# A change to a kernel

A Trainium2 kernel in Tile for eight cores. Each change is traced through the code before it is run; then its result is given, and at the end why.

## The inputs

From the reference program:

~~~python
kernel_name = 'mk_prb_d1_jaxref_r8_a4035f'
~~~

The reference program's inputs, by name, type and shape, before any split over the cores:

~~~text
L0_attn_hidden_states: bfloat16 [16, 256, 128]
L0_attn_Wq: bfloat16 [128, 128]
L0_attn_bq: bfloat16 [128]
L0_attn_Wk: bfloat16 [128, 128]
L0_attn_bk: bfloat16 [128]
L0_attn_Wv: bfloat16 [128, 128]
L0_attn_bv: bfloat16 [128]
L0_ffn_norm1_w: bfloat16 [128]
L0_ffn_norm2_w: bfloat16 [128]
L0_ffn_Wq: bfloat16 [128, 128]
L0_ffn_Wdkv: bfloat16 [64, 128]
L0_ffn_Wuk: bfloat16 [128, 64]
L0_ffn_Wuv: bfloat16 [128, 64]
L0_ffn_Wo: bfloat16 [128, 128]
L0_ffn_ln_g: bfloat16 [64]
L0_ffn_ln_b: bfloat16 [64]
L0_ffn_gate_w: bfloat16 [4, 128]
L0_ffn_gate_b: bfloat16 [4]
L0_ffn_W1: bfloat16 [4, 512, 128]
L0_ffn_b1: bfloat16 [4, 512]
L0_ffn_W2: bfloat16 [4, 128, 512]
L0_ffn_b2: bfloat16 [4, 128]
~~~

## The kernel

This version passes the check below.

~~~python
import ml_dtypes
import numpy as np
from concourse import bass, mybir
from concourse.libnrt import (
    CoreAddress,
    get_dma_mask_from_physical,
    logical_to_physical_core_id,
)
F32 = mybir.dt.float32
BF16 = mybir.dt.bfloat16
ACT = mybir.ActivationFunctionType
ALU = mybir.AluOpType
AX = mybir.AxisListType
ENG = mybir.EngineType
SAFE = 70.0
def input_shard_spec():
    return {"L0_attn_hidden_states": (("core_a", "core_b", "hbm"), None, None)}
def _consts():
    p = np.arange(128)
    ident = np.eye(128)
    rot = np.zeros((128, 128))
    for h in range(16):
        for d in range(4):
            rot[8 * h + d + 4, 8 * h + d] = -1.0
            rot[8 * h + d, 8 * h + d + 4] = 1.0
    jm = np.zeros((128, 4))
    jm[p, (p // 8) % 4] = 1.0
    ho = np.zeros((128, 16))
    ho[p, p // 8] = 1.0
    a = np.concatenate([ident, rot, jm, ho, np.ones((128, 1))], axis=1)
    freq = 1.0 / 10000.0 ** ((p % 4) / 4.0)
    ang = freq[:, None] * np.arange(256)[None, :]
    avg = np.zeros((128, 128))
    avg[p, p // 2] = 0.25
    row0 = np.zeros((128, 128))
    row0[0] = 1.0
    b = np.concatenate([np.cos(ang), np.sin(ang), avg, row0], axis=1)
    key = np.arange(256)[None, None, :]
    qry = 2 * p[:, None, None] + np.arange(2)[None, :, None]
    c = np.where(key <= qry, 0.0, -1e30).reshape(128, 512)
    return [t.astype(ml_dtypes.bfloat16) for t in (a, b, c)]
def kernel(tc, ins, outs):
    nc = tc.nc
    I = {k.replace("L0_", ""): v for k, v in ins.items()}
    out = outs[0]
    x_in = I["attn_hidden_states"]
    ca_np, cb_np, cc_np = _consts()
    ca_d = nc.inline_tensor(ca_np)
    cb_d = nc.inline_tensor(cb_np)
    cc_d = nc.inline_tensor(cc_np)
    v, s, g_, t_ = nc.vector, nc.scalar, nc.gpsimd, nc.tensor
    with (
        tc.sbuf_pool(name="sb", bufs=1) as sb,
        tc.psum_pool(name="psS", bufs=2) as psS,
        tc.psum_pool(name="psO", bufs=1) as psO,
        tc.psum_pool(name="psA", bufs=3) as psA,
    ):
        def T(shape, dt, name):
            return sb.tile(shape, dt, name=name)
        def R(shape, dt, name, bufs=2):
            return sb.tile(shape, dt, name=name, tag=name, bufs=bufs)
        def PA(shape, dt=F32):
            return psA.tile(shape, dt, name="pa", tag="pa")
        def PO(shape=(128, 2, 16, 9)):
            return psO.tile(list(shape), F32, name="po", tag="po")
        def PSS(shape, dt=F32):
            return psS.tile(shape, dt, name="S", tag="S")
        x = T([128, 4, 128], BF16, "x")
        nc.sync.dma_start(
            out=x[:].rearrange("p (b a) d -> p b (a d)", a=2), in_=x_in.rearrange("b (p a) d -> p b (a d)", a=2)
        )
        ca = T([128, ca_np.shape[1]], BF16, "ca")
        s.dma_start(out=ca[:], in_=ca_d[:, :])
        ident, IR = ca[:, 0:128], ca[:, 0:256]
        jmask, hones, one1 = ca[:, 256:260], ca[:, 260:276], ca[:, 276:277]
        cols = T([128, 4], BF16, "cols")
        def column(eng, k, nm, n=128):
            eng.dma_start(out=cols[0:n, k : k + 1], in_=I[nm].rearrange("(p o) -> p o", o=1))
        column(nc.sync, 0, "ffn_norm1_w")
        wdkv = T([64, 128], BF16, "wdkv")
        nc.sync.dma_start(out=wdkv[:], in_=I["ffn_Wdkv"][:, :])
        wq_f = T([128, 128], BF16, "wq_f")
        s.dma_start(out=wq_f[:], in_=I["ffn_Wq"][:, :])
        mhalf = T([128, 4], F32, "mhalf")
        v.memset(mhalf[:], -0.5)
        warm = T([128, 1], F32, "warm")
        s.activation(warm[:], mhalf[:, 0:1], ACT.Exp)
        cb = T([128, cb_np.shape[1]], BF16, "cb")
        nc.sync.dma_start(out=cb[:], in_=cb_d[:, :])
        cs = cb[:, 0:512].rearrange("p (a t) -> p a t", a=2)
        avg, row0 = cb[:, 512:640], cb[:, 640:768]
        column(g_, 2, "ffn_ln_g", 64)
        column(g_, 3, "ffn_ln_b", 64)
        wukv = T([128, 2, 64], BF16, "wukv")
        nc.sync.dma_start(out=wukv[:, 0, :], in_=I["ffn_Wuk"][:, :])
        nc.sync.dma_start(out=wukv[:, 1, :], in_=I["ffn_Wuv"][:, :])
        gw = T([4, 128], BF16, "gw")
        nc.sync.dma_start(out=gw[:], in_=I["ffn_gate_w"][:, :])
        column(nc.sync, 1, "ffn_norm2_w")
        wo = T([128, 128], BF16, "wo")
        nc.sync.dma_start(out=wo[:], in_=I["ffn_Wo"][:, :])
        wqkv = T([128, 384], BF16, "wqkv")
        brow = T([128, 384], BF16, "brow")
        v.memset(brow[:], 0.0)
        for k, c in enumerate("qkv"):
            nc.sync.dma_start(out=wqkv[:, 128 * k : 128 * k + 128], in_=I["attn_W" + c][:, :])
        for k, c in enumerate("qkv"):
            nc.sync.dma_start(out=brow[0:1, 128 * k : 128 * k + 128], in_=I["attn_b" + c].rearrange("(o p) -> o p", o=1))
        w1T = T([128, 4, 512], BF16, "w1T")
        nc.sync.dma_start_transpose(out=w1T[:].rearrange("p e h -> p (e h)").unsqueeze(1), in_=I["ffn_W1"].rearrange("e h d -> (e h) d"))
        w2T = T([128, 4, 512], BF16, "w2T")
        nc.sync.dma_start_transpose(out=w2T[:], in_=I["ffn_W2"].rearrange("e d h -> (e d) h"))
        gb = T([128, 4], BF16, "gb")
        nc.sync.dma_start(out=gb[:], in_=I["ffn_gate_b"].rearrange("(o p) -> o p", o=1).to_broadcast([128, 4]))
        b1 = T([128, 512], BF16, "b1")
        v.memset(b1[:], 0.0)
        nc.sync.dma_start(out=b1[0:4, :], in_=I["ffn_b1"][:, :])
        b2 = T([128, 128], BF16, "b2")
        v.memset(b2[:], 0.0)
        nc.sync.dma_start(out=b2[0:4, :], in_=I["ffn_b2"][:, :])
        cm = T([128, 2, 256], BF16, "cm")
        nc.sync.dma_start(out=cm[:].rearrange("p a c -> p (a c)"), in_=cc_d[:, :])
        tie = T([128, 2, 4], F32, "tie")
        for e in range(4):
            v.memset(tie[:, :, e], 4.0 - e)
        vx = T([128, 4, 16, 9], BF16, "vx")
        g_.memset(vx[:], 1.0)
        oh16 = T([128, 2, 2, 128], BF16, "oh16")
        v.memset(oh16[:], 0.0)
        ones = T([128, 128], BF16, "ones")
        v.memset(ones[:], 1.0)
        P1z = [T([128, 2, 4, 256], BF16, f"P1z{n}") for n in range(4)]
        for n in range(4):
            if n < 2:
                v.memset(P1z[n][:, :, :, 0:128], 0.0)
        bad = T([128, 1], BF16, "bad")
        v.memset(bad[:], 0.0)
        colf = T([128, 4], F32, "colf")
        xn16 = T([128, 4, 128], BF16, "xn16")
        h116 = T([128, 4, 128], BF16, "h116")
        nmr = T([128, 4], F32, "nmr")
        hT = T([128, 512], BF16, "hT")
        xT = T([128, 512], BF16, "xT")
        xrT = T([128, 512], BF16, "xrT")
        mv = T([128, 4, 2], F32, "mv")
        ve = T([128, 2, 4], F32, "ve")
        rr = T([128, 2, 4], F32, "rr")
        rstd, rh = rr[:, 0, :], rr[:, 1, :]
        def ln_stats(b):
            s2 = slice(2 * b, 2 * b + 2)
            sts = []
            for i in (2 * b, 2 * b + 1):
                sts.append(R([128, 6], F32, "st", 4))
                v.bn_stats(sts[-1][:], x[:, i, :])
            for k, i in enumerate((2 * b, 2 * b + 1)):
                v.bn_aggr(mv[:, i, :], sts[k][:])
            v.tensor_scalar(ve[:, 1, s2], mv[:, s2, 1], 1.0 + 1e-6, 1e-11, ALU.mult, ALU.add)
            g_.tensor_tensor(rh[:, s2], ve[:, 1, s2], mhalf[:, 0:2], ALU.pow)
        def ln_rstd():
            v.tensor_scalar(ve[:, 0, :], mv[:, :, 1], 1e-5, None, ALU.add)
            g_.tensor_tensor(rstd, ve[:, 0, :], mhalf[:], ALU.pow)
        def ln_h(b):
            pt = PA([128, 256], BF16)
            for k, i in enumerate((2 * b, 2 * b + 1)):
                v.tensor_scalar(h116[:, i, :], x[:, i, :], mv[:, i, 0:1], rh[:, i : i + 1], ALU.subtract, ALU.mult)
                t_.transpose(pt[:, 128 * k : 128 * k + 128], h116[:, i, :], ident)
            dst = hT[:, 256 * b : 256 * b + 256].rearrange("p (c a) -> p a c", a=2)
            src = pt[:].rearrange("p (a c) -> p a c", a=2)
            s.copy(dst, src)
        wqT = T([128, 256], BF16, "wqT")
        wdT = T([128, 64], BF16, "wdT")
        wkvT = T([64, 384], BF16, "wkvT")
        def mla_weights_q():
            p = PA([128, 64])
            t_.matmul(p[:], wdkv[:], ident[0:64, 0:64], start=True, stop=True)
            s.activation(wdT[:], p[:], ACT.Copy, scale=colf[:, 0:1])
            p = PA([128, 256])
            t_.matmul(p[:], wq_f[:], IR, start=True, stop=True)
            s.activation(wqT[:], p[:], ACT.Copy, scale=colf[:, 0:1])
        def mla_weights_kv():
            p = PA([64, 384])
            t_.matmul(p[:, 0:256], wukv[:, 0, :], IR, start=True, stop=True)
            t_.matmul(p[:, 256:384], wukv[:, 1, :], ident, start=True, stop=True)
            s.copy(wkvT[:], p[:])
        qT = T([128, 4, 512], BF16, "qT")
        qra = T([128, 512], BF16, "qra")
        kT = T([128, 512], BF16, "kT")
        latT = T([64, 512], BF16, "latT")
        lat = T([128, 4, 64], BF16, "lat")
        mvl = T([128, 4, 2], F32, "mvl")
        rl = T([128, 4], F32, "rl")
        jmf = T([128, 4], F32, "jmf")
        pzs, pqs, pts, pvs, pks, pxs = {}, {}, {}, {}, {}, {}
        def mla_z(b):
            s2 = slice(2 * b, 2 * b + 2)
            pz = pzs[b] = PO([128, 2, 64]) if b == 0 else PA([128, 2, 64])
            for k in range(2):
                i = 2 * b + k
                t_.matmul(pz[:, k, :], hT[:, 128 * i : 128 * i + 128], wdT[:], start=True, stop=True)
        def mla_zstats(b):
            s2 = slice(2 * b, 2 * b + 2)
            pz = pzs[b]
            sts = [R([128, 6], F32, "st", 4) for k in range(2)]
            for k in range(2):
                v.bn_stats(sts[k][:], pz[:, k, :])
            for k in range(2):
                v.bn_aggr(mvl[:, 2 * b + k, :], sts[k][:])
            tm2 = R([128, 2], F32, "tm2")
            v.tensor_scalar(tm2[:], mvl[:, s2, 1], 1e-5, None, ALU.add)
            g_.tensor_tensor(rl[:, s2], tm2[:], mhalf[:, 0:2], ALU.pow)
        def mla_q(b):
            sl = slice(256 * b, 256 * b + 256)
            pq = PSS([128, 2, 256])
            for k in range(2):
                t_.matmul(pq[:, k, :], wqT[:, 128 * k : 128 * k + 128], hT[:, sl], start=True, stop=True)
            pqs[b] = pq
        def mla_qrope(b):
            sl = slice(256 * b, 256 * b + 256)
            qc = R([128, 2, 256], BF16, "qc")
            v.tensor_tensor(qc[:], pqs[b][:], cs, ALU.mult)
            v.tensor_tensor(qra[:, sl], qc[:, 0, :], qc[:, 1, :], ALU.add)
        def mla_qmask(b):
            sl = slice(256 * b, 256 * b + 256)
            for j in range(4):
                v.tensor_scalar(qT[:, j, sl], qra[:, sl], jmask[:, j : j + 1], None, ALU.mult)
        def mla_lat(b):
            sl = slice(256 * b, 256 * b + 256)
            pt = PA([64, 2, 128], BF16)
            for k in range(2):
                i = 2 * b + k
                v.tensor_scalar(lat[:, i, :], pzs[b][:, k, :], mvl[:, i, 0:1], rl[:, i : i + 1], ALU.subtract, ALU.mult)
                t_.transpose(pt[:, k, :], lat[:, i, :], ident)
            pts[b] = pt
        def mla_latT(b):
            sl = slice(256 * b, 256 * b + 256)
            pt = pts[b]
            s.activation(latT[:, sl], pt[:].rearrange("p a c -> p (a c)"), ACT.Identity, bias=colf[0:64, 3:4], scale=colf[0:64, 2:3])
        def mla_kv(b):
            s2 = slice(2 * b, 2 * b + 2)
            sl = slice(256 * b, 256 * b + 256)
            pk = PA([128, 2, 256])
            for k in range(2):
                t_.matmul(pk[:, k, :], wkvT[:, 128 * k : 128 * k + 128], latT[:, sl], start=True, stop=True)
            pv = PA([128, 2, 128])
            for k in range(2):
                i = 2 * b + k
                t_.matmul(pv[:, k, :], latT[:, 128 * i : 128 * i + 128], wkvT[:, 256:384], start=True, stop=True)
            pks[b], pvs[b] = pk, pv
        def mla_krope(b):
            sl = slice(256 * b, 256 * b + 256)
            kc = R([128, 2, 256], BF16, "qc")
            v.tensor_tensor(kc[:], pks[b][:], cs, ALU.mult)
            v.tensor_tensor(kT[:, sl], kc[:, 0, :], kc[:, 1, :], ALU.add)
        def mla_v(b):
            s2 = slice(2 * b, 2 * b + 2)
            pv = pvs[b]
            s.copy(
                vx[:, s2, :, 0:8].rearrange("p a h d -> p (a h) d"),
                pv[:].rearrange("p a (h d) -> p (a h) d", d=8),
            )
        sqk = T([128, 2, 512], BF16, "sqk")
        mqk = T([16, 2], F32, "mqk")
        flag = T([1, 1], mybir.dt.int32, "flag")
        def bound_square(n):
            src = (qra, kT)[n]
            g_.tensor_tensor(sqk[:, n, :], src[:], src[:], ALU.mult)
        def bound_max(n):
            p = PA([16, 512])
            t_.matmul(p[:], hones, sqk[:, n, :], start=True, stop=True)
            v.tensor_reduce(mqk[:, n : n + 1], p[:], AX.X, ALU.max)
        def bound_flag():
            ok = T([16, 1], F32, "ok")
            v.tensor_tensor(ok[:], mqk[:, 0:1], mqk[:, 1:2], ALU.mult)
            v.tensor_scalar(ok[:], ok[:], 8.0 * SAFE ** 2, None, ALU.is_lt)
            v.tensor_scalar(bad[0:16, :], ok[:], -1.0, 1.0, ALU.mult, ALU.add)
            p = PA([1, 1])
            t_.matmul(p[:], bad[:], one1, start=True, stop=True)
            v.tensor_copy(flag[:], p[:])
        attn = T([128, 4, 128], BF16, "attn")
        scale = float(8.0 ** -0.5)
        def normalise(b, po):
            rs = R([128, 2, 16], F32, "rs")
            v.reciprocal(rs[:], po[:, :, :, 8])
            v.tensor_tensor(
                attn[:, 2 * b : 2 * b + 2, :].rearrange("p a (h d) -> p (a h) d", d=8),
                po[:, :, :, 0:8].rearrange("p a h d -> p (a h) d"),
                rs[:].rearrange("p a h -> p (a h)").unsqueeze(2).to_broadcast([128, 32, 8]),
                ALU.mult,
            )
        def att_scores(b, n):
            c0 = 256 * b
            gp, r = n % 2, n // 2
            S = PSS([128, 2, 512])
            for gi in range(2):
                g = 2 * gp + gi
                rows = slice(32 * g, 32 * g + 32)
                if r == 0:
                    lhs, rhs = kT[rows, c0 + 128 : c0 + 256], qT[rows, :, c0 + 128 : c0 + 256]
                else:
                    lhs, rhs = kT[rows, c0 : c0 + 128], qT[rows, 2 * r - 2 : 2 * r, c0 : c0 + 256]
                t_.matmul(S[:, gi, :], lhs, rhs, start=True, stop=True, tile_position=(32 * g, 0))
            return S
        masks = []
        def att_exp(b, n, S):
            gp, r = n % 2, n // 2
            if r == 0:
                P = P1z[2 * b + gp][:].rearrange("p g j q -> p (g j) q")[:, :, 128:256]
                s.activation(P, S[:].rearrange("p g (j q) -> p (g j) q", j=4), ACT.Exp, scale=scale)
                masks.append(g_.affine_select(P, P, pattern=[[0, 8], [1, 128]], compare_op=ALU.is_ge, fill=0.0, base=0, channel_multiplier=-1))
                return None
            P = R([128, 4, 256], BF16, "P0", 4)
            s.activation(P[:].rearrange("p j q -> p (j q)"), S[:].rearrange("p g c -> p (g c)"), ACT.Exp, scale=scale)
            g_.affine_select(
                P[:, :, 0:128], P[:, :, 0:128], pattern=[[0, 4], [1, 128]],
                compare_op=ALU.is_ge, fill=0.0, base=0, channel_multiplier=-1,
            )
            return P
        def att_pv(b, n, P, po):
            gp, r = n % 2, n // 2
            for gi in range(2):
                for jj in range(2):
                    j = 2 * r - 2 + jj
                    h = 4 * (2 * gp + gi) + j
                    for k in range(2):
                        t_.matmul(po[:, k, h, :], P1z[2 * b + gp][:, gi, j, k::2], vx[:, 2 * b + 1, h, :], start=True, stop=False)
                        t_.matmul(po[:, k, h, :], P[:, 2 * gi + jj, k::2], vx[:, 2 * b, h, :], start=False, stop=True)
        def attention_max(b):
            po = PO()
            for k in range(2):
                for g in range(4):
                    rows = slice(32 * g, 32 * g + 32)
                    sc = R([128, 4, 256], F32, "sc", 1)
                    for hh in range(2):
                        S = PSS([128, 2, 256])
                        for jj in range(2):
                            t_.matmul(
                                S[:, jj, :], qT[rows, 2 * hh + jj, 256 * b + k : 256 * b + 256 : 2], kT[rows, 256 * b : 256 * b + 256],
                                start=True, stop=True, tile_position=(32 * g, 0),
                            )
                        v.scalar_tensor_tensor(
                            sc[:, 2 * hh : 2 * hh + 2], S[:], scale, cm[:, k, :].unsqueeze(1).to_broadcast([128, 2, 256]), ALU.mult, ALU.add
                        )
                    mx = R([128, 4], F32, "mx", 1)
                    v.tensor_reduce(mx[:], sc[:], AX.X, ALU.max)
                    v.tensor_tensor(sc[:], sc[:], mx[:].unsqueeze(2).to_broadcast([128, 4, 256]), ALU.subtract)
                    pe = R([128, 4, 256], BF16, "pe", 1)
                    s.activation(pe[:], sc[:], ACT.Exp)
                    pp = PA([128, 4, 2, 128], BF16)
                    for j in range(4):
                        for c in range(2):
                            t_.transpose(pp[:, j, c, :], pe[:, j, 128 * c : 128 * c + 128], ident)
                    peT = R([128, 4, 2, 128], BF16, "peT", 1)
                    v.tensor_copy(peT[:], pp[:])
                    for j in range(4):
                        h = 4 * g + j
                        for c in range(2):
                            t_.matmul(po[:, k, h, :], peT[:, j, c, :], vx[:, 2 * b + c, h, :], start=(c == 0), stop=(c == 1))
            normalise(b, po)
        eq = T([128, 4, 128], BF16, "eq")
        kn = T([128, 4, 128], BF16, "kn")
        kv = T([128, 4, 128], BF16, "kv")
        qeT = T([128, 512], BF16, "qeT")
        nmx = T([128, 4, 2], F32, "nmx")
        sm = T([128, 4, 2], F32, "sm")
        rsm = T([128, 4, 2], F32, "rsm")
        base = T([128, 4, 128], F32, "base")
        pls = {}
        def lm_x(b):
            pt = PA([128, 2, 128], BF16)
            for k in range(2):
                i = 2 * b + k
                s.activation(xn16[:, i, :], x[:, i, :], ACT.Identity, bias=nmr[:, i : i + 1], scale=rstd[:, i : i + 1])
                t_.transpose(pt[:, k, :], xn16[:, i, :], ident)
            pxs[b] = pt
        def lm_xT(b):
            pt = pxs[b]
            s.copy(xT[:, 256 * b : 256 * b + 256], pt[:].rearrange("p a c -> p (a c)"))
        def lm_proj(i):
            pl = pls[i] = PA([128, 384])
            t_.matmul(pl[:], xT[:, 128 * i : 128 * i + 128], wqkv[:], start=True, stop=False)
            t_.matmul(pl[:], row0, brow[:], start=False, stop=True)
        def lm_max(i):
            pl = pls[i]
            v.tensor_reduce(nmx[:, i, :], pl[:, 0:256].rearrange("p (a c) -> p a c", a=2), AX.X, ALU.max, negate=True)
        def lm_exp(i):
            pl = pls[i]
            s.activation(eq[:, i, :], pl[:, 0:128], ACT.Exp, bias=nmx[:, i, 0:1], accum_out=sm[:, i, 0:1])
            s.activation(kn[:, i, :], pl[:, 128:256], ACT.Exp, bias=nmx[:, i, 1:2], accum_out=sm[:, i, 1:2])
        def lm_kn(i):
            pl = pls[i]
            v.reciprocal(rsm[:, i, :], sm[:, i, :])
            v.tensor_scalar(kn[:, i, :], kn[:, i, :], rsm[:, i, 1:2], None, ALU.mult)
            v.tensor_tensor(kv[:, i, :], kn[:, i, :], pl[:, 256:384], ALU.mult)
        def landmark_b(b):
            pt = PA([128, 2, 128], BF16)
            for k in range(2):
                t_.transpose(pt[:, k, :], eq[:, 2 * b + k, :], ident)
            v.tensor_copy(qeT[:, 256 * b : 256 * b + 256], pt[:].rearrange("p a c -> p (a c)"))
            pm = PA([128, 128])
            for k in range(2):
                t_.matmul(pm[:], avg, kn[:, 2 * b + k, :], start=(k == 0), stop=(k == 1))
            klm = R([128, 128], BF16, "klm")
            v.tensor_copy(klm[:], pm[:])
            yield
            pmg = PA([128, 2, 128])
            for k in range(2):
                t_.matmul(pmg[:, 1, :], kn[:, 2 * b + k, :], kv[:, 2 * b + k, :], start=(k == 0), stop=(k == 1))
            t_.matmul(pmg[:, 0, :], klm[:], klm[:], start=True, stop=True)
            mg = R([128, 2, 128], BF16, "mg")
            s.copy(mg[:], pmg[:])
            yield
            pg = PA([128, 128])
            t_.matmul(pg[:], mg[:, 0, :], mg[:, 1, :], start=True, stop=True)
            MG = R([128, 128], BF16, "MG")
            s.copy(MG[:], pg[:])
            yield
            pl2 = PA([128, 2, 128])
            for k in range(2):
                i = 2 * b + k
                t_.matmul(pl2[:, k, :], qeT[:, 128 * i : 128 * i + 128], MG[:], start=True, stop=True)
            for k in range(2):
                i = 2 * b + k
                v.scalar_tensor_tensor(base[:, i, :], pl2[:, k, :], rsm[:, i, 0:1], x[:, i, :], ALU.mult, ALU.add)
            yield
        woX = T([128, 136], BF16, "woX")
        gwf = T([128, 4], F32, "gwf")
        gw16 = T([128, 8], BF16, "gw16")
        wgf = T([128, 4], F32, "wgf")
        sgw = T([128, 4], F32, "sgw")
        lgx = T([128, 4, 4], F32, "lgx")
        def hi_lo(dst, src):
            v.tensor_copy(dst[:, 0:4], src)
            v.tensor_tensor(dst[:, 4:8], src, dst[:, 0:4], ALU.subtract)
        def x_transpose():
            p = PSS([128, 4, 128], BF16)
            for i in range(4):
                t_.transpose(p[:, i, :], x[:, i, :], ident)
            s.copy(xrT[:], p[:].rearrange("p a c -> p (a c)"))
        def w1_scale(e):
            v.tensor_scalar(w1T[:, e, :], w1T[:, e, :], colf[:, 1:2], None, ALU.mult)
        def wo_transpose():
            p = PA([128, 128], BF16)
            t_.transpose(p[:], wo[:], ident)
            pts["wo"] = p
        def gate_weights():
            v.tensor_copy(colf[:, 1:2], cols[:, 1:2])
            p = PA([128, 4])
            t_.matmul(p[:], gw[:], ident[0:4, 0:4], start=True, stop=True)
            yield
            v.tensor_scalar(gwf[:], p[:], colf[:, 1:2], None, ALU.mult)
            hi_lo(gw16, gwf[:])
            yield
            p = PA([128, 2, 2, 4])
            t_.matmul(p[:, 0].rearrange("p a c -> p (a c)"), wo[:], gw16[:], start=True, stop=True)
            t_.matmul(p[:, 1].rearrange("p a c -> p (a c)"), ones[:], gw16[:], start=True, stop=True)
            pc = R([128, 2, 2, 4], F32, "pc")
            v.tensor_copy(pc[:], p[:])
            v.tensor_tensor(wgf[:], pc[:, 0, 0, :], pc[:, 0, 1, :], ALU.add)
            v.tensor_tensor(sgw[:], pc[:, 1, 0, :], pc[:, 1, 1, :], ALU.add)
            hi_lo(woX[:, 128:136], wgf[:])
            yield
            p = PA([128, 4, 2, 4])
            for i in range(4):
                t_.matmul(p[:, i].rearrange("p a c -> p (a c)"), xrT[:, 128 * i : 128 * i + 128], gw16[:], start=True, stop=True)
            lt = R([128, 4, 2, 4], F32, "lt")
            v.tensor_copy(lt[:], p[:])
            v.tensor_tensor(lgx[:], lt[:, :, 0, :], lt[:, :, 1, :], ALU.add)
            v.tensor_tensor(
                lt[:, :, 0, :], mv[:, :, 0].unsqueeze(2).to_broadcast([128, 4, 4]),
                sgw[:].unsqueeze(1).to_broadcast([128, 4, 4]), ALU.mult,
            )
            v.tensor_tensor(lgx[:], lgx[:], lt[:, :, 0, :], ALU.subtract)
            v.tensor_tensor(lgx[:], lgx[:], rstd.unsqueeze(2).to_broadcast([128, 4, 4]), ALU.mult)
            yield
        bs2 = T([128, 4, 128], F32, "bs2")
        osb = T([128, 4, 128], BF16, "osb")
        attnT = T([128, 512], BF16, "attnT")
        def tail(b):
            s2 = slice(2 * b, 2 * b + 2)
            pt = PA([128, 2, 128], BF16)
            for k in range(2):
                t_.transpose(pt[:, k, :], attn[:, 2 * b + k, :], ident)
            v.tensor_copy(attnT[:, 256 * b : 256 * b + 256], pt[:].rearrange("p a c -> p (a c)"))
            pw = PA([128, 2, 136]) if b == 0 else PO((128, 2, 136))
            t_.matmul(pw[:, :, 0:128], ident, xn16[:, s2, :], start=True, stop=False)
            yield
            for k in range(2):
                i = 2 * b + k
                t_.matmul(pw[:, k, 0:128], attnT[:, 128 * i : 128 * i + 128], woX[:, 0:128], start=False, stop=False)
                t_.matmul(pw[:, k, 128:136], attnT[:, 128 * i : 128 * i + 128], woX[:, 128:136], start=False, stop=(k == 1))
            yield
            ss = R([128, 2], F32, "ss")
            for k in range(2):
                sq = R([128, 128], F32, "sq", 4)
                s.activation(sq[:], pw[:, k, 0:128], ACT.Square, scale=float(128.0 ** -0.5), accum_out=ss[:, k : k + 1])
            yield
            r2 = R([128, 2], F32, "r2")
            v.tensor_scalar(ss[:], ss[:], 1e-6, None, ALU.add)
            g_.tensor_tensor(r2[:], ss[:], mhalf[:, 0:2], ALU.pow)
            lg = R([128, 2, 4], F32, "lg")
            v.tensor_tensor(lg[:], pw[:, :, 128:132], lgx[:, s2, :], ALU.add)
            v.tensor_tensor(lg[:], pw[:, :, 132:136], lg[:], ALU.add)
            yield
            lm = R([128, 2], F32, "lm")
            for k in range(2):
                v.scalar_tensor_tensor(lg[:, k, :], lg[:, k, :], r2[:, k : k + 1], gb[:], ALU.mult, ALU.add)
            x2r = R([128, 2, 128], BF16, "x2r")
            for k in range(2):
                s.activation(x2r[:, k, :], pw[:, k, 0:128], ACT.Copy, scale=r2[:, k : k + 1])
            v.tensor_reduce(lm[:], lg[:], AX.X, ALU.max)
            for k in range(2):
                v.scalar_tensor_tensor(lg[:, k, :], lg[:, k, :], lm[:, k : k + 1], tie[:, k, :], ALU.is_ge, ALU.mult)
            lt = R([128, 2], F32, "lt2")
            v.tensor_reduce(lt[:], lg[:], AX.X, ALU.max)
            oh = R([128, 2, 4], F32, "oh")
            v.tensor_tensor(oh[:], lg[:], lt[:].unsqueeze(2).to_broadcast([128, 2, 4]), ALU.is_equal)
            v.tensor_tensor(oh16[:, b, :, 0:4], lg[:], lt[:].unsqueeze(2).to_broadcast([128, 2, 4]), ALU.is_equal)
            yield
            po = PA([128, 2, 128], BF16)
            for k in range(2):
                t_.transpose(po[:, k, :], oh16[:, b, k, :], ident)
            ohT = R([128, 256], BF16, "ohT")
            s.copy(ohT[:], po[:].rearrange("p a c -> p (a c)"))
            yield
            xmT = R([128, 4, 2, 128], BF16, "xmT")
            xms = [R([128, 4, 128], BF16, "xm", 4) for k in range(2)]
            for k in range(2):
                for e in range(4):
                    if k == 0 or e < 2:
                        v.tensor_scalar(xms[k][:, e, :], x2r[:, k, :], oh[:, k, e : e + 1], None, ALU.mult)
                    else:
                        s.activation(xms[k][:, e, :], x2r[:, k, :], ACT.Copy, scale=oh[:, k, e : e + 1])
            for k in range(2):
                pxm = PA([128, 4, 128], BF16)
                for e in range(4):
                    t_.transpose(pxm[:, e, :], xms[k][:, e, :], ident)
                (v.tensor_copy if k == 0 else s.copy)(xmT[:, :, k, :], pxm[:])
            yield
            hsb = R([128, 4, 256], BF16, "hsb")
            for j in range(4):
                H = PSS([128, 256])
                for e in range(4):
                    t_.matmul(H[:], w1T[:, e, 128 * j : 128 * j + 128], xmT[:, e].rearrange("p k c -> p (k c)"), start=(e == 0), stop=False)
                t_.matmul(H[:], b1[:, 128 * j : 128 * j + 128], ohT[:], start=False, stop=True)
                s.activation(hsb[:, j, :], H[:], ACT.Relu)
                yield
            for k in range(2):
                t_.matmul(pw[:, k, 0:128], ohT[:, 128 * k : 128 * k + 128], b2[:], start=False, stop=True, skip_group_check=True)
            v.tensor_tensor(bs2[:, s2, :], base[:, s2, :], pw[:, :, 0:128], ALU.add)
            yield
            pys = []
            for k in range(2):
                i = 2 * b + k
                py = PA([128, 4, 128])
                for j in range(4):
                    t_.matmul(py[:], hsb[:, j, 128 * k : 128 * k + 128], w2T[:, j], start=(j == 0), stop=(j == 3))
                pys.append(py)
                yield
            for k, e in ((0, 0), (0, 1), (0, 2), (1, 0), (0, 3), (1, 1), (1, 2), (1, 3)):
                i = 2 * b + k
                dst = bs2[:, i, :] if e < 3 else osb[:, i, :]
                v.scalar_tensor_tensor(dst, pys[k][:, e, :], oh[:, k, e : e + 1], bs2[:, i, :], ALU.mult, ALU.add)
            yield
        recv = T([128, 8, 4, 128], BF16, "recv")
        ov = out.rearrange("(r b) (p a) d -> r p b (a d)", b=2, a=2)
        def step(gen, n=1):
            for _ in range(n):
                next(gen, None)
        def run(gen):
            for _ in gen:
                pass
        with tc.manual_schedule(engines={ENG.PE, ENG.Activation, ENG.DVE, ENG.Pool}):
            gw_, lb0, lb1 = gate_weights(), landmark_b(0), landmark_b(1)
            t0, t1 = tail(0), tail(1)
            ln_stats(0)
            ln_stats(1)
            v.tensor_copy(colf[:, 0:1], cols[:, 0:1])
            ln_rstd()
            x_transpose()
            mla_weights_q()
            ln_h(0)
            ln_h(1)
            mla_z(0)
            mla_q(0)
            mla_z(1)
            mla_weights_kv()
            mla_zstats(0)
            v.scalar_tensor_tensor(nmr[:], mv[:, :, 0], -1.0, rstd, ALU.mult, ALU.mult)
            mla_zstats(1)
            for n in (2, 3):
                g_.memset(P1z[n][:, :, :, 0:128], 0.0)
            v.tensor_copy(colf[0:64, 2:4], cols[0:64, 2:4])
            mla_lat(0)
            lm_x(0)
            mla_latT(0)
            lm_xT(0)
            mla_kv(0)
            mla_qrope(0)
            mla_q(1)
            lm_x(1)
            mla_v(0)
            mla_qmask(0)
            wo_transpose()
            lm_xT(1)
            s.copy(woX[:, 0:128], pts["wo"][:])
            mla_krope(0)
            S = {0: att_scores(0, 0)}
            mla_qrope(1)
            S[1] = att_scores(0, 1)
            step(gw_)
            lm_proj(0)
            mla_lat(1)
            step(gw_)
            lm_max(0)
            P = {0: att_exp(0, 0, S[0])}
            def before(n):
                if n == 0:
                    mla_qmask(1)
                    step(gw_)
                elif n == 1:
                    bound_square(0)
                    mla_latT(1)
                    lm_exp(0)
                elif n == 2:
                    lm_exp(1)
                elif n == 3:
                    bound_square(1)
                elif n == 4:
                    lm_exp(2)
                elif n == 5:
                    lm_exp(3)
                elif n == 9:
                    step(t0)
                elif n == 10:
                    step(t0, 2)
            def after(n):
                if n == 0:
                    lm_proj(1)
                    lm_max(1)
                elif n == 1:
                    mla_kv(1)
                    lm_kn(0)
                elif n == 2:
                    mla_krope(1)
                    lm_proj(2)
                    lm_kn(1)
                elif n == 3:
                    lm_max(2)
                    mla_v(1)
                    lm_proj(3)
                    w1_scale(0)
                    w1_scale(1)
                elif n == 4:
                    lm_max(3)
                    w1_scale(2)
                    w1_scale(3)
                    lm_kn(2)
                    step(gw_)
                elif n == 5:
                    lm_kn(3)
                elif n == 8:
                    step(t0)
                    step(lb0)
            po = {}
            for n in range(12):
                if n:
                    P[n] = att_exp(n // 6, n % 6, S[n])
                before(n)
                if n + 2 < 12:
                    S[n + 2] = att_scores((n + 2) // 6, (n + 2) % 6)
                m = n - 1
                if m % 6 == 2:
                    po[m // 6] = PO()
                if m >= 0 and m % 6 >= 2:
                    att_pv(m // 6, m % 6, P[m], po[m // 6])
                if m % 6 == 5 and m > 0:
                    normalise(m // 6, po[m // 6])
                after(n)
            step(t0)
            step(lb0)
            att_pv(1, 5, P[11], po[1])
            step(t0, 2)
            normalise(1, po[1])
            step(t1)
            step(t0)
            step(lb0)
            step(t1)
            step(lb1)
            step(t1, 2)
            step(t0)
            step(lb0)
            step(t0)
            step(t1)
            step(t0)
            step(lb1)
            step(t1, 2)
            step(t0)
            bound_max(0)
            bound_max(1)
            step(t0)
            step(lb1)
            step(t0)
            step(lb1)
            step(t1)
            bound_flag()
            run(t0)
            run(t1)
            unsafe = nc.values_load(
                flag[0:1, 0:1], engines=[ENG.PE, ENG.Activation, ENG.DVE, ENG.Pool], min_val=0, max_val=16
            )
        with tc.If(unsafe != 0, preferred_fallthrough_block=False):
            for b in range(2):
                attention_max(b)
                run(tail(b))
        tc.hold_ready_signals([list(range(8))], behind=masks[1].ins)
        with tc.collective(replica_groups=[list(range(8))], shared_outs=[recv[:]], sems=1) as cc:
            for arm in tc.SwitchCoreId([ENG.Pool, ENG.SP, ENG.Activation], n=128):
                rank = arm.logical % 8
                chip0 = arm.logical - rank
                if rank:
                    dst = logical_to_physical_core_id(chip0, arm.node_id_4)
                    ca_ = CoreAddress.from_physical(dst)
                    cc.remote_dma(
                        recv[:, rank, :, :], osb[:], remote_sem=cc.sems[0],
                        pid=ca_.pnc, routing_id=ca_.rid,
                        dma_engine_mask=get_dma_mask_from_physical(arm.pa.phys, dst),
                    )
                else:
                    cc.wait_entry_barrier(synchronizes=[recv[:]])
                    total = 0
                    for r in range(1, 8):
                        src = logical_to_physical_core_id(chip0 + r, arm.node_id_4)
                        total += bin(get_dma_mask_from_physical(src, arm.pa.phys)).count("1")
                    nc.sync.dma_start(out=ov[0], in_=osb[:].rearrange("p (b a) d -> p b (a d)", a=2))
                    cc.wait_inc(cc.sems[0], total, acquire=[recv[:]])
                    rv = recv[:].rearrange("p r (b a) d -> p r b (a d)", a=2)
                    for eng, lo, hi in ((nc.sync, 1, 4), (nc.scalar, 4, 8)):
                        for b in range(2):
                            eng.dma_start(out=ov[lo:hi, :, b].rearrange("r p f -> p r f"), in_=rv[:, lo:hi, b])
~~~

## The check

Each version is built for the chip and then run in the instruction-level simulator with its race detector on. The run must end, and the outputs must be finite and agree with the reference within bounds. A version can fail by a data race, a semaphore race, a deadlock, NaN or inf, wrong values, a read of memory that it has not written, or a refusal by the build. The simulator fills memory that was never written with NaN and refuses most reads of bytes that still belong to an earlier tile. Tile gives a tile its slot at its first write; tiles of one tag take their slots in the order in which the code first writes them, while other ready work may be reordered; a deadlock over slots is found when the kernel is built.

## Change 1, to the kernel above

~~~diff
--- before.py
+++ after.py
@@ -264,10 +264,13 @@
         def bound_square(n):
             src = (qra, kT)[n]
             g_.tensor_tensor(sqk[:, n, :], src[:], src[:], ALU.mult)
-        def bound_max(n):
-            p = PA([16, 512])
-            t_.matmul(p[:], hones, sqk[:, n, :], start=True, stop=True)
-            v.tensor_reduce(mqk[:, n : n + 1], p[:], AX.X, ALU.max)
+        def bound_sum():
+            pb = pts["bound"] = PSS([16, 2, 512])
+            for n in range(2):
+                t_.matmul(pb[:, n, :], hones, sqk[:, n, :], start=True, stop=True)
+        def bound_max():
+            for n in range(2):
+                v.tensor_reduce(mqk[:, n : n + 1], pts["bound"][:, n, :], AX.X, ALU.max)
         def bound_flag():
             ok = T([16, 1], F32, "ok")
             v.tensor_tensor(ok[:], mqk[:, 0:1], mqk[:, 1:2], ALU.mult)
@@ -544,10 +547,6 @@
                 t_.matmul(H[:], b1[:, 128 * j : 128 * j + 128], ohT[:], start=False, stop=True)
                 s.activation(hsb[:, j, :], H[:], ACT.Relu)
                 yield
-            for k in range(2):
-                t_.matmul(pw[:, k, 0:128], ohT[:, 128 * k : 128 * k + 128], b2[:], start=False, stop=True, skip_group_check=True)
-            v.tensor_tensor(bs2[:, s2, :], base[:, s2, :], pw[:, :, 0:128], ALU.add)
-            yield
             pys = []
             for k in range(2):
                 i = 2 * b + k
@@ -556,6 +555,10 @@
                     t_.matmul(py[:], hsb[:, j, 128 * k : 128 * k + 128], w2T[:, j], start=(j == 0), stop=(j == 3))
                 pys.append(py)
                 yield
+            for k in range(2):
+                t_.matmul(pw[:, k, 0:128], ohT[:, 128 * k : 128 * k + 128], b2[:], start=False, stop=True, skip_group_check=True)
+            v.tensor_tensor(bs2[:, s2, :], base[:, s2, :], pw[:, :, 0:128], ALU.add)
+            yield
             for k, e in ((0, 0), (0, 1), (0, 2), (1, 0), (0, 3), (1, 1), (1, 2), (1, 3)):
                 i = 2 * b + k
                 dst = bs2[:, i, :] if e < 3 else osb[:, i, :]
@@ -681,28 +684,30 @@
             att_pv(1, 5, P[11], po[1])
             step(t0, 2)
             normalise(1, po[1])
+            bound_sum()
             step(t1)
             step(t0)
+            bound_max()
+            step(t1)
             step(lb0)
+            step(t1, 2)
+            step(t0)
+            bound_flag()
+            step(t0)
             step(t1)
             step(lb1)
-            step(t1, 2)
-            step(t0)
-            step(lb0)
             step(t0)
             step(t1)
             step(t0)
-            step(lb1)
-            step(t1, 2)
-            step(t0)
-            bound_max(0)
-            bound_max(1)
-            step(t0)
-            step(lb1)
+            step(t1)
+            step(lb0)
             step(t0)
             step(lb1)
             step(t1)
-            bound_flag()
+            step(lb1)
+            step(t0)
+            step(t1)
+            step(lb1)
             run(t0)
             run(t1)
             unsafe = nc.values_load(
~~~

### Trace

1. Hunks in order.
- Hunk 1: `bound_max(n)` with a "pa" tile `[16, 512]` becomes `bound_sum()`, which puts one "S" tile `[16, 2, 512]` in `pts["bound"]`, and `bound_max()`, which reduces it into `mqk`.
- Hunk 2: in `tail`, the `b2` matmuls into `pw` and the `bs2` add leave their place before the `py` products.
- Hunk 3: they return after both `py` tiles, with one yield.
- Hunk 4: the interleaving after `normalise(1, po[1])` is reordered. It touches tags "pa" (3 slots), "S" (2) and "po" (1).

2. Hunk 1, size and legality. `[16, 2, 512]` in F32 is 4096 bytes per partition, the size of the `att_scores` tile `[128, 2, 512]`, so the "S" slot does not grow. Each matmul writes `pb[:, n, :]`, 512 fp32 values, exactly one bank, and has `start=True`. `v.tensor_reduce` has one PSUM input and an SBUF output. The key "bound" in `pts` collides with neither 0, 1 nor "wo".

3. Hunk 1, who writes `sqk`? `bound_square(0)` runs in `before(1)` and `bound_square(1)` in `before(3)`. The second reads `kT`, whose second half comes from `mla_krope(1)` in `after(2)`. Both precede `bound_sum()`, so every byte is written first. `mqk` is complete at `bound_max()`, before `bound_flag()`. `flag` is written before `values_load`.

4. Hunk 1, "S" slots. `bound_sum` takes one and t0's first `H` the other. `bound_max()` then releases the first on DVE, with nothing from PE needed behind t0's first `H`. t0's second `H` comes later in the code. The first `H` is released by `s.activation(..., ACT.Relu)`. No cycle there.

5. Number the yields of the new `tail`: 1 `pt`, `attnT`, `pw` seeded; 2 `woX` products; 3 squares; 4 `r2`, `lg`; 5 `oh`; 6 `ohT`; 7 `xmT`; 8 to 11 the four `H`; 12 `py` for k=0; 13 `py` for k=1; 14 `b2` and `bs2`; 15 the final sums. Before the change the `b2` step was 12 and the `py` steps were 13 and 14. `landmark_b` has four: 1 `pt`, `pm`; 2 `pmg`; 3 `pg`; 4 `pl2`.

6. Values of hunks 2 and 3. `pw` still gets `b2` after `x2r` and `lg` have read it, and `bs2` is written before step 15 reads it. The `b2` matmul has `start=False` on columns that `pw` already wrote, with no other tile in that bank while `pw` lives, so it adds. `base` for b=0 comes from lb0 step 4, and for b=1 from lb1 step 4; both stand earlier in the code than the respective step 14. The arithmetic is unchanged.

7. Lifetime of `pw`. `pw = PA([128, 2, 136]) if b == 0 else PO((128, 2, 136))`: t0's `pw` takes a "pa" slot at step 1, and its last accessor is now step 14. Thus during steps 12 and 13 t0 holds `pw`, and the two `py` tiles stay live until step 15. That is 3 of the 3 slots of `psA` with `bufs=3`. Does any other "pa" tile start between steps 13 and 14?

8. Run the driver. `after(8)` does t0.1 and lb0.1; `before(9)` t0.2; `before(10)` t0.3 and t0.4. After the loop: t0.5, lb0.2, `att_pv`, t0.6, t0.7, `normalise(1)`, `bound_sum`, t1.1, t0.8, `bound_max`, t1.2, lb0.3, t1.3, t1.4, t0.9, `bound_flag`, t0.10, t1.5, lb1.1, t0.11, t1.6, t0.12, t1.7, lb0.4, t0.13, lb1.2, t1.8, lb1.3, t0.14, t1.9, lb1.4, then t0.15 and the rest of t1.

9. Slots up to t0.13. With `pw` in one slot, two remain. lb1.1 uses `pt` and `pm`, released by DVE copies. t1.6 uses a transpose tile released by `s.copy`. t0.12 takes one for `py` 0, leaving one. t1.7 needs two `pxm` tiles in turn: the first is released by `v.tensor_copy`, the second by `s.copy`, both depending only on earlier PE work. lb0.4 takes the slot for `pl2`, released by the two `v.scalar_tensor_tensor` writes of `base`. t0.13 then takes it for `py` 1. All three are now held: `pw`, `py` 0, `py` 1.

10. lb1.2 next. `pmg = PA([128, 2, 128])` is first written by `t_.matmul(pmg[:, 1, :], kn[...], kv[...], ...)`. It needs a "pa" slot. The `py` slots free only after t0.15, whose `v.scalar_tensor_tensor(dst, pys[k][:, e, :], ...)` also reads `bs2` from t0.14. The `pw` slot frees only after t0.14's `v.tensor_tensor(bs2[...], base[...], pw[...])`, which needs t0.14's `t_.matmul(pw[:, k, 0:128], ohT..., b2[:], ...)`.

11. Can that matmul go first? It stands on PE behind `pmg`'s matmul in the code, and also behind t1.8 and lb1.3. The block is `tc.manual_schedule(engines={ENG.PE, ENG.Activation, ENG.DVE, ENG.Pool})`, naming PE, whose evident purpose is to keep the written order on those engines. Then PE stands at `pmg`, waiting for `pw`'s release; that release waits for a matmul later on PE. The Trainium skill's TensorE page states that matmuls start and complete in program order, and only weight loads are pulled ahead, so the chip does not dissolve the cycle either. If the builder could move ready PE work in this block, the `b2` matmul would be ready and would break it; the printed lines do not show `manual_schedule`'s body.

12. Is such waiting already present and harmless elsewhere? In `after(1)`, `mla_kv(1)` comes before `lm_kn(0)`: `pls[0]`, `pls[1]` and `pk` fill the slots, and `pv` waits for `lm_kn(0)`. That release is on DVE and needs no later PE instruction, so it clears. The cycle of step 10 differs because its release lies behind the waiting instruction on the same engine. Before the change t0's `pw` was finished at its old step 12, before either `py`, so one slot always remained for `pg`, `pl2` and the flag tile.

13. Remaining places. `bound_flag`'s "pa" tile comes at t0.9 with only `pw` held, and its copy frees it. t1's `pw` is in "po" after `normalise(1)` releases it, and t1's own `py` tiles come after t0.15. In the `tc.If` arm, `run(tail(0))` holds `pw` and two `py` tiles with nothing else started between, so three slots suffice there.

14. Weighing. Values, sizes, sources and the bound tile all close. The one fault is slot exhaustion: `pmg` of lb1.2 needs a fourth "pa" slot while the matmul that would release `pw` follows it on PE. With the written order kept on PE it is certain and is found when the kernel is built. The forecast is a deadlock; the remaining doubt is whether the manual block allows reordering.

Verdict before the run: it deadlocks (chance of passing: 14 in 100).

### Result

The version deadlocked.

~~~text
concourse.bass_interp.DeadlockException: Deadlock detected!
Tile pa_846 (needed by I-847, InstMatmult from kernel.py::410) is waiting for a slot of tag 'pa' (without tag= or offset=, a tile's tag is its name) of pool 'psA' (bufs=3); all of that tag's slots are held by pa_560, pa_808, pa_841.
If the tiles on a line above must be live at the same time, raise bufs= for their tag or give some of them another tag.
Core 0, ins I-848, InstMatmult from kernel.py::410 deadlocked waiting for instruction I-847, InstMatmult from kernel.py::410 to start in instruction I-848
Core 0, ins I-849, InstMatmult from kernel.py::411 deadlocked waiting for instruction I-848, InstMatmult from kernel.py::410 to start in instruction I-849
Core 0, ins I-851, InstTensorCopy from kernel.py::413 deadlocked waiting for instruction I-849, InstMatmult from kernel.py::411 to complete in instruction I-851
Core 0, ins I-851, InstTensorCopy from kernel.py::413 deadlocked waiting for instruction I-848, InstMatmult from kernel.py::410 to complete in instruction I-851
Core 0, ins I-854, InstMatmult from kernel.py::546 deadlocked waiting for instruction I-849, InstMatmult from kernel.py::411 to start in instruction I-854
Core 0, ins I-855, InstMatmult from kernel.py::546 deadlocked waiting for instruction I-854, InstMatmult from kernel.py::546 to start in instruction I-855
Core 0, ins I-856, InstMatmult from kernel.py::546 deadlocked waiting for instruction I-855, InstMatmult from kernel.py::546 to start in instruction I-856
Core 0, ins I-858, InstMatmult from kernel.py::547 deadlocked waiting for instruction I-857, InstMatmult from kernel.py::546 to start in instruction I-858
Core 0, ins I-859, InstActivation from kernel.py::548 deadlocked waiting for instruction I-858, InstMatmult from concourse/ker
~~~

## Trying a fix

Steps 9 to 11 found this fault: `pa_846` is `pmg` of lb1.2 at line 410, and holders `pa_560`, `pa_808`, `pa_841` are `pw`, `py` 0 and `py` 1 of t0. A repair must place t0.14, which releases `pw`, before lb1.2 on PE.

~~~diff
--- before.py
+++ after.py
@@ -703,8 +703,8 @@
             step(lb0)
             step(t0)
+            step(t0)
             step(lb1)
             step(t1)
             step(lb1)
-            step(t0)
             step(t1)
             step(lb1)
~~~

The `b2` matmuls now precede `pmg`, and the DVE add that frees `pw` needs only them and lb0.4's `base`. One "pa" slot then serves `pmg`, `pg` and `pl2` in turn, each freed by a copy or sum with no later PE work. The two `py` slots free in t0.15, before t1's `py`. The order of `b2` behind `py` stays. The remaining risk is a second fault hidden by the deadlock; the traced values and slots show none. Chance of passing: 92 in 100.

The patched version passed the check.

The check passed, so the waiting cycle is gone and no second fault showed; the patched version was not run on a chip. The patch cures the fault. "A repair must place t0.14" before lb1.2 is too strong: running lb1.2 to lb1.4 ahead of t0.13 would also leave them a slot. It gives up only the placing of lb1.2, t1.8 and lb1.3 between t0.13 and t0.14; hunks 1 to 3 stay, none proven alone.

## Why change 1 failed

The deciding rule is that, where an engine keeps the written order, a tile waiting there for a slot cannot be served by a release that depends on an instruction later on the same engine. It comes from `bufs=3` and from PE held in written order, which the chain of waits "to start" shows. Before change 1, `bs2` was formed ahead of either `py`, so t0's `pw` had ended and a slot was left.

On a chip. The build stops while the instructions are being ordered, so no program exists and nothing reaches a chip.

The trace in hindsight. The forecast reached the real cause. Step 10 decided it, on the count of steps 7 to 9, and the yields and the driver order recount the same.

Step 11 rested on the unprinted body of `manual_schedule`; the waits "to start" between successive matmuls settle that the written PE order binds here. The trace named no second fault, and the patched version showed none. The `mla_kv(1)` wait of step 12 stands in the patched version too, which ran through.

To carry over. When a block that holds a tile's last read moves later in an interleaved, manually ordered schedule, recount the live tiles of its tag at each first write between the old place and the new one. Where an engine keeps the written order and every slot of the tag is held, the cycle closes if each release depends on an instruction later on the waiting engine.
